# A change to a kernel

A Trainium2 kernel in Tile. Each change is traced through the code before it is run; then its result is given, and at the end why.

## The inputs

From the reference program:

~~~python
kernel_name = 'mk_flamingo_gated_d1_seqx_r8_c1d5ba'
~~~

The reference program's inputs, by name, type and shape:

~~~text
x: float32 [16, 128, 128]
ctx_768: float32 [16, 77, 96]
g_xattn: float32 [1]
g_ffn: float32 [1]
L0_xattn_Wq: float32 [128, 128]
L0_xattn_bq: float32 [128]
L0_xattn_Wkv: float32 [256, 96]
L0_xattn_bkv: float32 [256]
L0_xattn_Wo: float32 [128, 128]
L0_xattn_bo: float32 [128]
L0_ffn_Wg: float32 [4, 128, 4]
L0_ffn_bg: float32 [4, 4]
L0_ffn_W1: float32 [4, 128, 512]
L0_ffn_b1: float32 [4, 512]
L0_ffn_W2: float32 [4, 512, 128]
L0_ffn_b2: float32 [4, 128]
~~~

## The kernel

This version passes the check below. Parts that the changes do not touch are left out, as marked.

~~~python
import math
from contextlib import ExitStack
import concourse.bass as bass
import concourse.tile as tile
from concourse import mybir
from concourse._compat import with_exitstack
from concourse.bass import ds, ts
from concourse.masks import make_identity
F32 = mybir.dt.float32
I32 = mybir.dt.int32
AF = mybir.ActivationFunctionType
ALU = mybir.AluOpType
AX = mybir.AxisListType
PSUM = bass.MemoryType.PSUM
P = 128
NH = 16
DH = 8
EPS = 1e-5
PATH = [(3, 0), (3, 1), (0, 1), (0, 2), (1, 2), (3, 2)]
PAIR_AT = [1, 2, 6, 7, 11, 12]
BORDERS = {(0, 0): (1, 1), (0, 1): (0, 0), (1, 0): (3, 3), (1, 1): (2, 0), (2, 1): (4, 2)}
@with_exitstack
# ... lines 23 to 42 left out
):
    nc = tc.nc
    B, L, D = x.shape
    M, C = ctx_768.shape[1:]
    R, _, E = Wg.shape
    F = W1.shape[2]
    NF = F // P
    BB = 4
    NB = B // BB
    TB = BB * L
# ... lines 53 to 61 left out
        def __getattr__(self, name):
            f = getattr(nc.gpsimd, name)
            return lambda *a, **kw: tc.keep_in_program_order(f(*a, **kw))
    gp = Pinned()
    const = ctx.enter_context(tc.tile_pool(name="const", bufs=1))
    keep = ctx.enter_context(tc.tile_pool(name="keep", bufs=1))
    work = ctx.enter_context(tc.tile_pool(name="work", bufs=2))
    small = ctx.enter_context(tc.tile_pool(name="small", bufs=3))
    p_m = ctx.enter_context(tc.tile_pool(name="p_m", bufs=2, space=PSUM))
    scope = ExitStack()
    p_tr = scope.enter_context(tc.tile_pool(name="p_tr", bufs=2, space=PSUM))
    p_sc = scope.enter_context(tc.tile_pool(name="p_sc", bufs=2, space=PSUM))
    def banks2(name):
        return p_sc.tile([P, 2, 512], F32, tag="sc", name=name)
    def bank_tr(name):
        return p_tr.tile([P, 512], F32, tag="tr", name=name)
    def bank(name):
        return p_m.tile([P, 512], F32, tag="m", name=name)
    x_sb = keep.tile([P, B, D], F32, name="x_sb")
    ctx_sb = keep.tile([M, B, C], F32, name="ctx_sb")
    wkv_n = const.tile([P, 2, C], F32, name="wkv_n")
    wq_n = const.tile([D, D], F32, name="wq_n")
    cols_n = const.tile([E * NF, P], F32, name="cols_n")
    bqc = const.tile([P, 1], F32, name="bqc")
    wkT = const.tile([C + 1, D], F32, name="wkT")
    wvT = const.tile([C + 1, D], F32, name="wvT")
    nc.scalar.dma_start(wkv_n, Wkv.rearrange("(t p) c -> p t c", p=P))
    wg_sb = const.tile([D, R, E], F32, name="wg_sb")
# ... lines 90 to 94 left out
    ident = const.tile([P, P], F32, name="ident")
# ... lines 96 to 108 left out
    NROW = R * E + 2
    row_n = const.tile([1, NROW], F32, name="row_n")
# ... lines 111 to 115 left out
    bo_row = const.tile([1, D], F32, name="bo_row")
    nc.sync.dma_start(bo_row, bo.rearrange("(o d) -> o d", o=1))
    wo_n = const.tile([D, D], F32, name="wo_n")
    nc.sync.dma_start(wo_n, Wo)
    blk = const.tile([P, 2 * D], F32, name="blk")
    zero = const.tile([P, P], F32, name="zero")
    nc.vector.memset(zero, 0.0)
    ones = const.tile([1, P], F32, name="ones")
    nc.vector.memset(ones, 1.0)
    half = const.tile([P, BB], F32, name="half")
    nc.vector.memset(half, -0.5)
    HG = 4
    NG = NH // HG
    GW = HG * DH
    hmask = const.tile([P, HG], F32, name="hmask")
    NHALF = 2
    NT = B // NHALF
    NP = len(PATH)
    CW, ID, RW = 2 * D, 2 * D + E, 2 * D + 8
    rows = [keep.tile([P, NT, RW], F32, name=f"rows{i}") for i in range(NHALF)]
    hot = [keep.tile([P, P], F32, name=f"hot{i}") for i in range(NHALF)]
    GR = 32
    NR = P // GR
    cws = [keep.tile([P, P], F32, name=f"cws{i}") for i in range(NHALF)]
    def row(b, lo, n):
        return rows[b // NT][:, b % NT, lo : lo + n]
    akeep = ctx.enter_context(tc.tile_pool(name="akeep", bufs=1))
    MP = P // 2
    MR = M - MP
    HR = NH // 2
    HP = HG // 2
    vm = [akeep.tile([P, BB, HP * (D + 2 * DH)], F32, name=f"vm{i}") for i in range(2)]
    vr = [akeep.tile([HR * MR, BB, D], F32, name=f"vr{i}") for i in range(2)]
    nc.vector.memset(vm[0], 0.0)
    CT = 2 * MP + HR * MR
    ctxT = [akeep.tile([C + 1, BB, CT], F32, name=f"ctxT{i}") for i in range(2)]
    ctx0 = akeep.tile([C + 1, BB, M], F32, name="ctx0")
    gp.memset(ctx0[C : C + 1, :, :], 1.0)
    one = akeep.tile([P, HP, GW], F32, name="one")
# ... lines 155 to 158 left out
    one_r = akeep.tile([HR * MR, D], F32, name="one_r")
    def fill_left():
        gp.memset(one_r, 1.0)
        for base, sign in ((0, 1), (MR - 1, -1)):
            gp.affine_select(
                out=one_r, in_=one_r, compare_op=ALU.is_ge, fill=0.0, base=base,
                pattern=[[0, 2], [-sign * MR, HR], [0, DH]], channel_multiplier=sign,
            )
    wg_rows = const.tile([P, R, E, D], F32, name="wg_rows")
    W_2, W_B, WW = F, F + NF * D, F + NF * D + NF
    wall = const.tile([P, E, WW], F32, name="wall")
    dram = ctx.enter_context(tc.tile_pool(name="dram", bufs=1, space=bass.MemoryType.DRAM))
    wg_turned = dram.tile([R * E, D], F32, name="wg_turned")
    def load_experts():
        nc.sync.dma_start(wall[:, :, 0:W_2], W1.rearrange("e d f -> d e f"))
        for e in range(E):
            nc.sync.dma_start(
                wall[:, e, W_2:W_B].rearrange("p (c d) -> p c d", d=D),
                W2[e].rearrange("(c p) d -> p c d", p=P),
            )
        for g in range(NR):
            for t in range(2):
                at = g * GR + t * E
                nc.sync.dma_start(blk[at : at + E, ts(t, D)], b2)
    class Norm:
        def __init__(self, n, tag):
            self.mv = small.tile([P, n, 2], F32, tag=f"mv{tag}", name=f"mv{tag}")
            self.rstd = small.tile([P, n], F32, tag=f"rstd{tag}", name=f"rstd{tag}")
            self.n = n
        def stats(self, i, row):
            st = small.tile([P, 6], F32, tag="st", name="st")
            nc.vector.bn_stats(st, row)
            nc.vector.bn_aggr(self.mv[:, i, :], st)
        def scale(self):
            nc.vector.tensor_scalar(self.rstd, self.mv[:, :, 1], EPS, None, ALU.add)
            gp.tensor_tensor(self.rstd, self.rstd, half[:, 0 : self.n], ALU.pow)
        def apply(self, i, dst, row, eng):
            eng.tensor_scalar(
                dst, row, self.mv[:, i, 0:1], self.rstd[:, i : i + 1], ALU.subtract, ALU.mult
            )
    awork = ctx.enter_context(tc.tile_pool(name="awork", bufs=2))
    class SumNorm(Norm):
        def stats(self, i, row):
            mean, sq = self.mv[:, i, 0:1], self.mv[:, i, 1:2]
            junk = awork.tile([P, D], F32, tag="summed", name="summed")
            nc.scalar.activation(junk, row, AF.Identity, scale=1.0 / D, accum_out=mean)
            junk = awork.tile([P, D], F32, tag="summed", name="summed")
            nc.scalar.activation(junk, row, AF.Square, bias=mean, scale=-1.0, accum_out=sq)
        def scale(self):
            gp.tensor_scalar(self.rstd, self.mv[:, :, 1], 1.0 / D, EPS, ALU.mult, ALU.add)
            gp.tensor_tensor(self.rstd, self.rstd, half[:, 0 : self.n], ALU.pow)
    def mm(*args, **kw):
        nc.tensor.matmul(*args, **kw)
    def tp(*args):
        nc.tensor.transpose(*args)
    rows_b = const.tile([P, NROW], F32, name="rows_b")
    bo_b = const.tile([P, D], F32, name="bo_b")
    woT = const.tile([D, D], F32, name="woT")
    tg = const.tile([P, 2], F32, name="tg")
    NX = 6
    NPT = NP * NT
    NK = NPT + NP + 2 * NX
    num_p = const.tile([P, NT], I32, name="num_p")
    num = const.tile([P, NT], F32, name="num")
    edge = const.tile([P, 2, NT], F32, name="edge")
    tie = const.tile([P, E, E], F32, name="tie")
    steps_e = const.tile([P, 2, NP], F32, name="steps_e")
    below = const.tile([P, P], F32, name="below")
    ones_pp = const.tile([P, P], F32, name="ones_pp")
    before = const.tile([P, NK], F32, name="before")
    def routing_constants():
# ... lines 230 to 236 left out
        num_i = const.tile([P, NT], I32, name="num_i")
        g.iota(num_i, pattern=[[1, NT]], base=0, channel_multiplier=0)
        g.tensor_copy(num, num_i)
        edge_i = const.tile([P, 2, NT], I32, name="edge_i")
# ... lines 241 to 260 left out
        keys = const.tile([P, P], F32, name="keys")
        k3 = keys.rearrange("p (c t) -> p c t", t=NT)
        for at in range(E * E):
# ... lines 264 to 270 left out
        cols_k = const.tile([P, NK], F32, name="cols_k")
# ... lines 272 to 285 left out
        key_p = const.tile([P, 1], F32, name="key_p")
        nc.vector.tensor_reduce(key_p, keys, AX.X, ALU.add)
        nc.vector.tensor_scalar(before, cols_k, key_p, None, ALU.is_gt)
    curp = ctx.enter_context(tc.tile_pool(name="curp", bufs=2))
    sorted_rows = [dram.tile([NT * P, RW], F32, name=f"sorted{i}") for i in range(NHALF)]
    GATE_1, GATE_2 = 5, 10
    lgs, plans, loads = {}, {}, {}
    def after(ins, other, why):
        tc.add_manual_dep(
            ins.ins, other.ins.name,
            mybir.DependencyInfo(mybir.DependencyClass.Sync, mybir.DependencyReason.DATA),
            reason=why,
        )
    def advance(steps, n=None):
        while n is None or n > 0:
            try:
                next(steps)
            except StopIteration:
                return
            if n is not None:
                n -= 1
    def turn_rows(h, g, dst, ring=bank):
        ps = ring("ps_c")
        for j in range(BB):
            tp(ps[:, ts(j, P)], rows[h][:, g * BB + j, 0:D], ident)
        nc.scalar.copy(dst, ps)
    def turn_logits(h, g, ring=bank):
        gT = curp.tile([D, TB], F32, tag="gT", name="gT")
        turn_rows(h, g, gT, ring)
        return gT
    def logits(r, gT, ps=None):
        if ps is None:
            ps = bank("ps_lg")
        for j in range(BB):
            mm(ps[:, ts(j, E)], gT[:, ts(j, P)], wg_sb[:, r, :], start=True, stop=True)
        return ps
    def add_bg(h, r, g, ps):
        if g == 0:
            lgs[h] = small.tile([P, NT, E], F32, tag="lg", name="lg")
        nc.vector.tensor_tensor(
            lgs[h][:, ts(g, BB), :],
            ps[:, : BB * E].rearrange("p (t e) -> p t e", e=E),
            rows_b[:, ts(r, E)].unsqueeze(1).to_broadcast([P, BB, E]),
            ALU.add,
        )
    prods = {}
    def multiply(h, r, t, behind=None):
        prods[h, t] = work.tile([P, E, D], F32, tag="lp", name="lp", bufs=4)
        ins = gp.tensor_tensor(
            prods[h, t], rows[h][:, t, 0:D].unsqueeze(1).to_broadcast([P, E, D]), wg_rows[:, r],
            ALU.mult,
        )
        if behind is not None:
            after(ins, behind, "one tile for each piece of work")
    def sum_up(h, t):
        if h not in lgs:
            lgs[h] = small.tile([P, NT, E], F32, tag="lg", name="lg")
        nc.vector.tensor_reduce(lgs[h][:, t, :], prods.pop((h, t)), AX.X, ALU.add)
    def add_bg_all(h, r):
        nc.vector.tensor_tensor(
            lgs[h], lgs[h], rows_b[:, ts(r, E)].unsqueeze(1).to_broadcast([P, NT, E]), ALU.add
        )
    def gate(h, eng=nc.vector):
        lg = lgs.pop(h)
        n = NT
        d = small.tile([P, n, E, E], F32, tag="d", name="d")
# ... lines 352 to 361 left out
        top = small.tile([P, n, E], F32, tag="rank", name="rank")
# ... lines 363 to 374 left out
        mx = small.tile([P, n, 1], F32, tag="gmx", name="gmx")
# ... lines 376 to 379 left out
        dm = small.tile([P, n, E], F32, tag="dm", name="dm")
        nc.vector.tensor_tensor(dm, top, lg, ALU.mult)
        yield
        d2 = small.tile([P, n, 1], F32, tag="d2", name="d2")
# ... lines 384 to 393 left out
    def count(h):
        ps = bank("ps_n")
        mm(ps[:, :P], hot[h], ones_pp, start=True, stop=True)
        cnt = small.tile([P, P], F32, tag="cnt", name="cnt")
        nc.scalar.copy(cnt, ps[:, :P])
        return cnt
    def pairs_of(tile):
        return tile[:, NT:].rearrange("p (i n) -> p i n", i=3)[:, :, 0 : 2 * NT]
    def route(h, cnt):
        ps = bank("ps_pos")
        mm(ps[:, :NK], cnt, before, start=True, stop=False)
        mm(
            ps[:, :NPT].rearrange("p (i n) -> p i n", i=3), below, pairs_of(hot[h]),
            start=False, stop=True,
        )
        return ps
    def places(h, ps):
        pm = small.tile([P, NP, NT], F32, tag="pm", name="pm")
# ... lines 412 to 417 left out
        pos = small.tile([P, NT], F32, tag="pos", name="pos")
        nc.vector.tensor_reduce(pos, pm.rearrange("p c t -> p t c"), AX.X, ALU.add)
        pos_i = small.tile([P, NT], I32, tag="pos_i", name="pos_i")
        nc.vector.tensor_scalar(pos_i, pos, 4.0, None, ALU.mult)
        start = small.tile([P, NP + 2 * NX], F32, tag="start", name="start")
        nc.vector.tensor_copy(start, ps[:, NPT:NK])
        return pos_i, start
    def scatter(h, pos_i, t, done, behind):
        ins = nc.gpsimd.indirect_dma_start(
            out=sorted_rows[h],
            out_offset=bass.IndirectOffsetOnAxis(ap=pos_i[:, t : t + 1], axis=0),
            in_=rows[h][:, t, :],
            in_offset=None,
        )
        for other in done:
            tc.declare_no_dep(ins.ins, other.ins.name, reason="rows of their own")
        for ld in loads.get(h, []):
            after(ins, ld, "the rows before were loaded")
        if behind is not None:
            after(ins, behind, "one store for each piece of work")
        done.append(ins)
    def load(h, done):
        loads[h] = []
        for g in range(NT // BB):
            ins = nc.sync.dma_start(
                rows[h][:, ts(g, BB), :],
                sorted_rows[h].rearrange("(t p) w -> p t w", p=P)[:, ts(g, BB), :],
            )
            for st in done:
                after(ins, st, "all rows were stored")
            loads[h].append(ins)
    def plan(h, start):
        v = nc.vector
        n_e = 2 * NT
        nums = small.tile([P, n_e + NX], F32, tag="nums", name="nums")
        z = small.tile([P, NT, NP], F32, tag="z", name="z")
# ... lines 454 to 458 left out
        z2 = small.tile([P, NT, 2, NP], F32, tag="z2", name="z2")
# ... lines 460 to 468 left out
        y = small.tile([P, NX, NT - 1], F32, tag="y", name="y")
# ... lines 470 to 476 left out
        nums_i = small.tile([1, n_e + NX], I32, tag="nums_i", name="nums_i")
        v.tensor_copy(nums_i, nums[0:1, :])
        yield
        act = small.tile([P, 2, NX], F32, tag="act", name="act")
# ... lines 481 to 486 left out
        sel = small.tile([P, n_e, E], F32, tag="sel", name="sel")
# ... lines 488 to 492 left out
        selx = small.tile([P, NX, NT], F32, tag="selx", name="selx")
# ... lines 494 to 503 left out
    def take(h):
        return curp.tile([D, NT * P], F32, tag="curT", name="curT")
    def turn_half(h, g, c):
        turn_rows(h, g, c[:, ts(g, TB)])
    def turn_weights2(h):
        ps = bank("ps_cw")
        tp(ps[:, :P], cws[h], ident)
        cwT = curp.tile([P, P], F32, tag="cwT", name="cwT")
        nc.scalar.copy(cwT, ps[:, :P])
        return cwT
    def biases(cwT):
        pss = []
        for g, ps in enumerate((
            p_h.tile([P, 512], F32, tag="h", name="ps_bh"),
            p_y.tile([P, 512], F32, tag="y", name="ps_by"),
            bank("ps_b2"),
            bank("ps_b2"),
        )):
            at = slice(g * GR, (g + 1) * GR)
            mm(ps[:, : 2 * D], cwT[at, :], blk[at, :], start=True, stop=True)
            pss.append(ps)
        return pss
    def add_biases(h, g, pss):
        at = rows[h][:, ts(g, 2), 0:D]
        nc.vector.tensor_tensor(
            at, at, pss[g][:, : 2 * D].rearrange("p (t d) -> p t d", d=D), ALU.add
        )
    def keep_weights(h):
        nc.vector.tensor_copy(
            cws[h].rearrange("p (g c) -> p g c", c=GR)[:, :, 0 : 2 * E]
            .rearrange("p g (t e) -> p g t e", e=E),
            rows[h][:, :, CW:ID].rearrange("p (g t) e -> p g t e", t=2),
        )
    def piece_weights(h, sel, selx):
        cw = rows[h][:, :, CW:ID]
        w = small.tile([P, NT, 2, E], F32, tag="pw", name="pw")
# ... lines 540 to 543 left out
        pw = small.tile([P, 2 * NT], F32, tag="pws", name="pws")
        nc.vector.tensor_reduce(pw, w.rearrange("p t k e -> p (t k) e"), AX.X, ALU.add)
        wx = small.tile([P, 3, 2, NT], F32, tag="pwx", name="pwx")
# ... lines 547 to 551 left out
        pwx = small.tile([P, NX], F32, tag="pwxs", name="pwxs")
        nc.vector.tensor_reduce(pwx, wx.rearrange("p i j t -> p (i j) t"), AX.X, ALU.add)
        return pw, pwx
    def warm(n):
        ps = banks2("ps_warm")
        for _ in range(n):
            mm(ps[:, 0, :P], zero, zero, start=True, stop=True)
    junk = const.tile([1, 1], F32, name="junk")
    nc.scalar.copy(junk, zero[0:1, 0:1])
    wqT = const.tile([D, D], F32, name="wqT")
    def warm_tr(n):
        ps = bank_tr("ps_warm")
        for _ in range(n):
            mm(ps[:, :P], zero, zero, start=True, stop=True)
    def turn_wkv():
        ps = bank("ps_wkv")
        for t in range(2):
            tp(ps[:C, ts(t, P)], wkv_n[:, t, :], ident)
        for t, w in ((0, wkT), (1, wvT)):
            nc.vector.tensor_copy(
                w[0:C, :].rearrange("c (h d) -> c h d", d=DH),
                ps[:C, : 2 * D].rearrange("c (h t d) -> c t h d", t=2, d=DH)[:, t],
            )
    def turn_wq():
        ps = bank_tr("ps_wq")
        tp(ps[:, :P], wq_n, ident)
        nc.scalar.copy(wqT, ps[:, :P])
    kT = akeep.tile([D, B, M], F32, name="kT")
    qT = [akeep.tile([D, TB], F32, name=f"qT{i}") for i in range(NB)]
    norms = {}
    def norm_of(table, kind, b, n):
        norm = kind(n, f"{n}{kind.__name__[0]}")
        for j in range(n):
            table[b + j] = norm, j
    def stats_x(b):
        norm, j = norms[b]
        norm.stats(j, x_sb[:, b, :])
    def norm_x(b, eng):
        norm, j = norms[b]
        norm.apply(j, row(b, 0, D), x_sb[:, b, :], eng)
    def turn_ctx(i):
        ps = bank("ps_ct")
        for j in range(BB):
            tp(ps[:C, ts(j, M)], ctx_sb[:, i * BB + j, :], ident[:M, :M])
        if i == 0:
            nc.scalar.copy(ctx0[0:C, :, :].rearrange("c b m -> c (b m)"), ps[:C, : BB * M])
        else:
            spread_ctx(
                ctxT[i % 2][0:C, :, :], ps[:C, : BB * M].rearrange("c (b m) -> c b m", m=M)
            )
    def spread_ctx(dst, src):
        for lo, n, m0, m1 in ((0, 2, 0, MP), (2 * MP, HR, MP, M)):
            nc.scalar.copy(
                dst[:, :, lo : lo + n * (m1 - m0)].rearrange("c b (n m) -> c b n m", n=n),
                src[:, :, m0:m1].unsqueeze(2).to_broadcast([src.shape[0], BB, n, m1 - m0]),
            )
    def keys(i):
        ps = bank("ps_k")
        mm(
            ps[:, : BB * M].rearrange("d (b m) -> d b m", m=M), wkT,
            ctxT[i % 2][:, :, MP : MP + M] if i else ctx0, start=True, stop=True,
        )
        nc.scalar.copy(kT[:, ts(i, BB), :].rearrange("d b m -> d (b m)"), ps[:, : BB * M])
    xnTs = {}
    def turn_x(i, lo=0, hi=BB):
        ps = bank("ps_xt")
        for j in range(lo, hi):
            tp(ps[:, ts(j, P)], row(i * BB + j, 0, D), ident)
        at = slice(lo * P, hi * P)
        xnTs[i] = awork.tile([P, TB], F32, tag="xnT", name="xnT")
        nc.scalar.copy(xnTs[i][:, at], ps[:, at])
    def queries(i, lo=0, hi=BB):
        ps = bank("ps_q")
        at = slice(lo * P, hi * P)
        mm(ps[:, at], wqT, xnTs.pop(i)[:, at], start=True, stop=True)
        nc.scalar.activation(qT[i][:, at], ps[:, at], AF.Identity, bias=bqc)
    pss_v = {}
    def values(i, done=True):
        ps = pss_v[i] = bank("ps_v")
        for j in range(BB):
            mm(ps[:, ts(j, D)], ctxT[i % 2][:, j, 0 : 2 * MP], wvT, start=True, stop=True)
        if done:
            for j in range(BB):
                values_done(i, j, nc.scalar.copy)
    def values_done(i, j, copy):
        for k in range(2):
            copy(
                vm[i % 2][ts(k, MP), j, :]
                .rearrange("m (j n) -> m j n", j=HP)[:, :, k * DH : k * DH + D]
                .rearrange("m j (g n) -> m j g n", g=NG)[:, :, :, 0:DH],
                pss_v[i][ts(k, MP), ts(j, D)]
                .rearrange("m (g j k d) -> m k j g d", g=NG, j=HP, k=2)[:, k],
            )
    def values_left(i):
        ps = bank("ps_vr")
        for j in range(BB):
            mm(
                ps[: HR * MR, ts(j, D)], ctxT[i % 2][:, j, 2 * MP : CT], wvT,
                start=True, stop=True,
            )
        v = ps[: HR * MR, :].rearrange("m (b d) -> m b d", d=D)
        if i == 0:
            return v
        left = awork.tile([HR * MR, BB, D], F32, tag="left", name="left", bufs=1)
        nc.scalar.copy(left, v)
        values_left_done(i, left, gp)
    def values_left_done(i, v, eng):
        eng.tensor_tensor(
            vr[i % 2], v, one_r.unsqueeze(1).to_broadcast([HR * MR, BB, D]), ALU.mult
        )
    def spread_keys(b, eng=gp):
        km = awork.tile([D, HG, M], F32, tag="km", name="km")
        eng.tensor_tensor(
            km,
            kT[:, b, :].unsqueeze(1).to_broadcast([D, HG, M]),
            hmask.unsqueeze(2).to_broadcast([D, HG, M]),
            ALU.mult,
        )
        return km
    beats = []
    def scores(b, km):
        q = qT[b // BB][:, ts(b % BB, L)]
        scs = []
        for u in range(2):
            sc = banks2("sc")
            for g in range(2):
                at = slice((2 * u + g) * GW, (2 * u + g + 1) * GW)
                mm(
                    sc[:, g, : HG * M],
                    q[at, :],
                    km[at, :, :].rearrange("d h m -> d (h m)"),
                    start=True,
                    stop=True,
                )
            scs.append(sc)
        return scs
    def weights(scs, then=None):
        ex = awork.tile([P, NH * M], F32, tag="ex", name="ex")
        left = ex[:, NH * MP :].rearrange("l (h m) -> l h m", m=MR)
        d = awork.tile([P, NH, M], F32, tag="d", name="d", bufs=1)
        for u, sc in enumerate(scs):
            sv = sc[:, :, : HG * M].rearrange("l g (h m) -> l g h m", m=M)
            mx = small.tile([P, 2, HG], F32, tag="mx", name="mx")
            beats.append(nc.vector.tensor_reduce(mx, sv, AX.X, ALU.max))
            if u and then:
                then()
            nc.vector.tensor_tensor(
                d[:, ts(u, HR), :].rearrange("l (g h) m -> l g h m", h=HG),
                sv,
                mx.unsqueeze(3).to_broadcast([P, 2, HG, M]),
                ALU.subtract,
            )
            nc.scalar.activation(
                ex[:, ts(u, HR * MP)].rearrange("l (h m) -> l h m", m=MP),
                d[:, ts(u, HR), 0:MP], AF.Exp, scale=1.0 / math.sqrt(DH),
            )
        nc.scalar.activation(left, d[:, :, MP:M], AF.Exp, scale=1.0 / math.sqrt(DH))
        return ex
    def turn_weights(ex, exT, u):
        ps = bank_tr("ps_tr")
        if u < 2:
            for j in range(HR // 2):
                tp(ps[:, ts(j, L)], ex[:, ts(u * HR // 2 + j, 2 * MP)], ident)
            nc.scalar.copy(exT[:, ts(u, TB)], ps)
        else:
            for j in range(2):
                at = NH * MP + j * HR * MR
                tp(ps[: HR * MR, ts(j, L)], ex[:, at : at + HR * MR], ident)
            nc.scalar.copy(exT[: HR * MR, 2 * TB :], ps[: HR * MR, : 2 * L])
    def attend(b, exT):
        ps = bank("ps_av")
        i, j = b // BB % 2, b % BB
        for w in range(2):
            for k in range(HP + 1):
                for g in range(NG):
                    at = slice(g * GW, (g + 1) * GW)
                    if k < HP:
                        v = vm[i][:, j, k * D + g * GW : k * D + (g + 1) * GW]
                        weights, lo = one[:, k, :] if w == 0 else v, (g * HP + k) * L
                        moving = exT[:, lo : lo + L]
                    else:
                        weights = one_r[:, at] if w == 0 else vr[i][:, j, at]
                        lo = 2 * TB + g // 2 * L
                        moving = exT[: HR * MR, lo : lo + L]
                    mm(ps[at, ts(w, L)], weights, moving, start=(k == 0), stop=(k == HP))
        return ps
    def over_sums(ps):
        rs = awork.tile([D, L], F32, tag="rs", name="rs")
        nc.vector.reciprocal(rs, ps[:, 0:L])
        oT = awork.tile([D, L], F32, tag="oT", name="oT")
        beats.append(nc.vector.tensor_tensor(oT, ps[:, ts(1, L)], rs, ALU.mult))
        return oT
    def put_out(b, oT, bank):
        ps = bank("ps_o")
        mm(ps[:, :D], oT, woT, start=True, stop=True)
        nc.vector.scalar_tensor_tensor(
            row(b, D, D), ps[:, :D], tg[:, 0:1], x_sb[:, b, :],
            ALU.mult, ALU.add,
        )
    norms0 = Norm(1, "b"), Norm(1, "c"), Norm(BB - 2, "d")
    norms0[0].stats(0, x_sb[:, 0, :])
    norms0[0].scale()
    nc.vector.tensor_reduce(
        hmask, ident.rearrange("p (g k d) -> p k g d", k=HG, d=DH), AX.XY, ALU.add
    )
    fill_left()
    warm(6)
    norms0[0].apply(0, row(0, 0, D), x_sb[:, 0, :], nc.vector)
    turn_wkv()
    turn_ctx(0)
    warm_tr(1)
    turn_wq()
    turn_x(0, 0, 1)
    warm_tr(2)
    norms0[1].stats(0, x_sb[:, 1, :])
    norms0[1].scale()
    keys(0)
    warm_tr(1)
    queries(0, 0, 1)
    warm_tr(3)
    for j in range(2, BB):
        norms0[2].stats(j - 2, x_sb[:, j, :])
    norms0[2].scale()
    kms = {0: spread_keys(0, nc.vector), 1: spread_keys(1)}
    norms0[1].apply(0, row(1, 0, D), x_sb[:, 1, :], nc.vector)
    scs = scores(0, kms.pop(0))
    spread_ctx(ctxT[0], ctx0)
    turn_x(0, 1, 2)
    warm_tr(2)
    queries(0, 1, 2)
    values(0, False)
    left0 = values_left(0)
    warm_tr(3)
    ex = {0: weights(scs, lambda: values_done(0, 0, nc.scalar.copy))}
    values_left_done(0, left0, nc.vector)
    for j in range(1, BB):
        values_done(0, j, nc.vector.tensor_copy)
    for j in range(2, BB):
        norms0[2].apply(j - 2, row(j, 0, D), x_sb[:, j, :], gp)
    gp.memset(ctxT[1][C : C + 1, :, :], 1.0)
    gp.memset(blk, 0.0)
    load_experts()
    wgT = const.tile([R * E, D], F32, name="wgT")
    spread = {}
    def spread_rows():
        ps = spread[0] = bank_tr("ps_rows")
        mm(ps[:, :NROW], ones, row_n, start=True, stop=True)
        mm(ps[:, ts(1, D)], ones, bo_row, start=True, stop=True)
        tp(ps[:, 32 : 32 + E * NF], cols_n, ident[: E * NF, : E * NF])
        tp(ps[:, ts(2, D)], wo_n, ident)
        tp(ps[: R * E, ts(3, D)], wg_sb.rearrange("d r e -> d (r e)"), ident)
    def rows_done():
        ps = spread.pop(0)
        nc.vector.tensor_copy(rows_b, ps[:, :NROW])
        nc.scalar.activation(tg, rows_b[:, R * E : NROW], AF.Tanh)
# ... lines 807 to 812 left out
        )
        gp.tensor_scalar(bo_b, bo_b, tg[:, 0:1], None, ALU.mult)
        nc.sync.dma_start(wg_turned, wgT)
        nc.sync.dma_start(
            wg_rows.rearrange("p r e d -> p (r e) d"), wg_turned.unsqueeze(0).to_broadcast([P, R * E, D])
        )
    def residual(i):
        gp.tensor_tensor(
            x_sb[:, ts(i, BB), :], x_sb[:, ts(i, BB), :],
            bo_b.unsqueeze(1).to_broadcast([P, BB, D]), ALU.add,
        )
    norms1 = {}
    def stats_x1(b):
        norm, j = norms1[b]
        norm.stats(j, row(b, D, D))
        if j == norm.n - 1:
            norm.scale()
    def norm_x1(b, eng):
        norm, j = norms1[b]
        norm.apply(j, row(b, 0, D), row(b, D, D), eng)
    for b, kind, n in (
        (0, SumNorm, 4), (4, Norm, 3), (7, Norm, 1), (8, SumNorm, 4), (12, SumNorm, 2), (14, Norm, 2)
    ):
        norm_of(norms1, kind, b, n)
    for b, kind, n in ((4, Norm, 2), (6, SumNorm, 2), (8, Norm, 4), (12, SumNorm, 4)):
        norm_of(norms, kind, b, n)
    by_sums = [b for b in range(B) if type(norms1[b][0]) is SumNorm]
    extra = {b: [] for b in range(B)}
    early = {b: [] for b in range(B)}
    amid = {b: [] for b in range(B)}
    behind = {b: [] for b in range(B)}
    amid_exp = {b: [] for b in range(B)}
    constants = routing_constants()
    def spread_more():
        kms[3] = spread_keys(3)
    extra[0] += [
        lambda: turn_x(0, 2, BB), lambda: turn_ctx(1), spread_rows, lambda: queries(0, 2, BB)
    ]
    extra[1] += [lambda: keys(1)]
    amid[0] += [rows_done]
    behind[0] += [spread_more, lambda: residual(0)]
    amid[0] += [
        lambda: stats_x(6), lambda: stats_x(4), lambda: stats_x(5), lambda: norms[4][0].scale()
    ]
    behind[0] += [lambda: norm_x(4, gp), lambda: norm_x(5, gp)]
    extra[1] += [lambda: stats_x(7)]
    behind[1] += [lambda: norms[6][0].scale(), lambda: norm_x(6, gp), lambda: norm_x(7, gp), lambda: gp.memset(vm[1], 0.0)]
    extra[2] += [lambda: values_left(1), lambda: turn_x(1)]
    amid[2] += [lambda: queries(1)]
    extra[3] += [lambda: values(1)]
    behind[1] += [lambda: advance(constants, 1)]
    early[2] += [lambda: advance(constants, 2)]
    for b in (2, 5, 6):
        behind[b] += [lambda: advance(constants, 1)]
    for b, j in ((1, 8), (2, 9), (2, 10), (3, 11)):
        behind[b] += [lambda j=j: stats_x(j)]
    for b, j in ((6, 12), (7, 13), (8, 14), (8, 15)):
        amid_exp[b] += [lambda j=j: stats_x(j)]
    for i in range(2, NB):
        b = (i - 1) * BB
        at = b + i - 2
        behind[at - 1] += [
            lambda b=b: norms[b + BB][0].scale(), lambda b=b: norm_x(b + BB, gp),
            lambda b=b: norm_x(b + BB + 1, gp),
        ]
        early[at] += [lambda b=b: norm_x(b + BB + 2, gp), lambda b=b: norm_x(b + BB + 3, gp)]
        extra[b] += [lambda i=i: turn_ctx(i)]
        extra[b + 1] += [lambda i=i: keys(i), lambda i=i: values_left(i)]
        early[b + 2] += [lambda i=i: turn_x(i)]
        extra[b + 2] += [lambda i=i: queries(i)]
        extra[b + 3] += [lambda i=i: values(i)]
    for i in range(1, NB):
        extra[i * BB - 1] += [lambda i=i: residual(i)]
    for b in by_sums:
        if b < 13:
            amid_exp[b + 2] += [lambda b=b: stats_x1(b)]
    for b, js in ((5, (0, 1)), (6, (2, 3)), (7, (4, 5, 6))):
        behind[b] += [lambda j=j: norm_x1(j, gp) for j in js]
    behind[8] += [lambda: norm_x1(7, nc.vector)]
    early[B - 1] += [lambda j=j: norm_x1(j, gp) for j in range(8, 12)]
    first, stores = {}, []
    def turned0(g):
        first["gT"] = turn_logits(0, g)
    def logits0(g):
        first["lg"] = logits(0, first["gT"])
    def logits0_done(g):
        add_bg(0, 0, g, first["lg"])
    def gate0():
        first["gate"] = gate(0, gp)
        advance(first["gate"], GATE_1)
    def counted0():
        first["cnt"] = count(0)
    def routed0():
        first["ps"] = route(0, first["cnt"])
    def placed0():
        first["pos"], start = places(0, first["ps"])
        first["plan"] = plan(0, start)
    def stored0(t):
        scatter(0, first["pos"], t, stores, beats[-1])
    early[7] += [lambda: turned0(0)]
    behind[7] += [lambda: logits0(0), lambda: logits0_done(0)]
    extra[9] += [lambda: turned0(1)]
    amid[9] += [lambda: logits0(1), lambda: logits0_done(1)]
    behind[9] += [gate0]
    behind[10] += [counted0, lambda: advance(first["gate"], GATE_2 - GATE_1)]
    extra[11] += [lambda: advance(first["gate"], 1)]
    behind[11] += [lambda: advance(first["gate"]), routed0, placed0, lambda: stored0(0)]
    stores_at = {(12, 0): 1, (12, 1): 2, (12, 2): 3, (13, 0): 4, (13, 1): 5, (13, 2): 6, (14, 0): 7}
    for b in range(12, 15):
        behind[b] += [lambda: advance(first["plan"], 5)]
    def number(nums_i, i, n, top):
        return nc.values_load_multi_w_load_instructions(
            nums_i[0:1, i : i + n], engines=[mybir.EngineType.DVE], min_val=0, max_val=top,
            skip_runtime_bounds_check_because="a sum of at most one number in that range",
        )[1]
# ... lines 928 to 931 left out
    NU = len(units)
    AHEAD = 4
    state = {}
    pieces = {}
    def bring(p, i):
        h = p % NHALF
        kind, k = units[i]
        c, nums_i = state[p]["c"], state[p]["nums"]
        if kind == "tile":
            (e,) = number(nums_i, k, 1, E - 1)
            wb = work.tile([P, WW], F32, tag="wb", name="wb", bufs=AHEAD + 1)
# ... lines 943 to 945 left out
        else:
            (t,) = number(nums_i, 2 * NT + 2 * k[0] + k[1], 1, NT - 1)
            wb = wall[:, k[0] + k[1], :]
            moving = work.tile([D, P], F32, tag="cx", name="cx", bufs=len(BORDERS))
# ... lines 950 to 955 left out
    def begin():
        advance(first["plan"])
        sel, selx, nums_i = plans.pop(0)
        state[0] = {"c": take(0), "nums": nums_i, "sel": (sel, selx)}
        for i in range(2):
            bring(0, i)
    def begin_more():
        for i in range(2, AHEAD):
            bring(0, i)
        add_bg(1, 0, 0, first["lg1"])
    extra[B - 1] += [begin]
    behind[B - 1] += [begin_more]
    o = {}
    for b in range(B):
        if b + 2 < B and b + 2 not in kms:
            kms[b + 2] = spread_keys(b + 2)
        exT = awork.tile([P, 2 * TB + 2 * L], F32, tag="exT", name="exT")
        turn_weights(ex[b], exT, 0)
        for f in early[b]:
            f()
        if b + 1 < B:
            scs = scores(b + 1, kms.pop(b + 1))
        turn_weights(ex[b], exT, 1)
        turn_weights(ex.pop(b), exT, 2)
        for f in extra[b]:
            f()
        def put_before(b=b):
            if b:
                put_out(b - 1, o.pop(b - 1), bank_tr)
            for f in amid_exp[b]:
                f()
        if b + 1 < B:
            ex[b + 1] = weights(scs, put_before)
        else:
            put_before()
        if b and b - 1 not in by_sums:
            stats_x1(b - 1)
        ps_av = attend(b, exT)
        if b == B - 1:
            nc.scalar.activation(junk, zero[0:1, 0:1], AF.Gelu_apprx_tanh)
            stats_x1(13)
            gT1 = turn_logits(1, 0, bank_tr)
            turn_half(0, 0, state[0]["c"])
            first["lg1"] = logits(0, gT1, banks2("ps_lg")[:, 0, :])
            for j in (12, 13):
                norm_x1(j, gp)
        for f in amid[b]:
            f()
        o[b] = over_sums(ps_av)
        for f in behind[b]:
            f()
        n = len(beats)
        for k in range(3):
            if (b, k) in stores_at:
# ... lines 1010 to 1013 left out
    p_h = ctx.enter_context(tc.tile_pool(name="p_h", bufs=3, space=PSUM))
    p_y = ctx.enter_context(tc.tile_pool(name="p_y", bufs=3, space=PSUM))
    out_rows = out.rearrange("b l d -> (b l) d")
    stored = []
    def first_layer(pc):
        wb, moving, at = pc
        ps = p_h.tile([P, 512], F32, tag="h", name="ps_h")
        hT = work.tile([P, NF, P], F32, tag="hT", name="hT", bufs=4)
        for fc in range(NF):
            mm(ps[:, ts(fc, P)], wb[:, ts(fc, P)], moving, start=True, stop=True)
        for fc in range(NF):
            nc.scalar.activation(
                hT[:, fc, :], ps[:, ts(fc, P)], AF.Gelu_apprx_tanh,
                bias=wb[:, W_B + fc : W_B + fc + 1],
            )
        return hT
    def second_layer(pc, hT, w):
        wb, moving, at = pc
        y = p_y.tile([P, 512], F32, tag="y", name="ps_y")[:, 0:D]
        for fc in range(NF):
            mm(
                y, hT[:, fc, :], wb[:, W_2 + fc * D : W_2 + (fc + 1) * D],
                start=(fc == 0), stop=(fc == NF - 1),
            )
        return nc.vector.scalar_tensor_tensor(at, y, w, at, ALU.mult, ALU.add)
    def gated(h, t):
        res = work.tile([P, D], F32, tag="res", name="res", bufs=4)
        nc.vector.scalar_tensor_tensor(
            res, rows[h][:, t, 0:D], tg[:, 1:2], rows[h][:, t, D : 2 * D], ALU.mult, ALU.add
        )
        return res
    def finish(h, t, id_i, res=None):
        if res is None:
            res = gated(h, t)
        ins = nc.gpsimd.indirect_dma_start(
            out=out_rows,
            out_offset=bass.IndirectOffsetOnAxis(ap=id_i[:, t : t + 1], axis=0),
            in_=res,
            in_offset=None,
        )
        for other in stored:
            tc.declare_no_dep(ins.ins, other.ins.name, reason="rows of their own")
        stored.append(ins)
    late = []
    sums = []
    def phase(p, first_mid=()):
# ... lines 1060 to 1064 left out
        for i, f in enumerate(first_mid):
            mid[i].append(f)
        if r == R - 1:
            id_i = small.tile([P, NT], I32, tag="id_i", name="id_i")
            nc.vector.tensor_copy(id_i, rows[h][:, :, ID])
        def at(where, i):
            def put(f):
                where[i].append(f)
                return f
            return put
        at(mid, 0 if p else 1)(lambda: turn_half(h, 1, state[p]["c"]))
        @at(mid, 6)
        def _():
            v["cwT"] = turn_weights2(h)
        @at(mid, 10)
        def _():
            v["pss"] = biases(v["cwT"])
            add_biases(h, 0, v["pss"])
            add_biases(h, 1, v["pss"])
        at(mid, 11)(lambda: add_biases(h, 2, v["pss"]))
        at(mid, 12)(lambda: add_biases(h, 3, v["pss"]))
        if ro < R:
            s = 1
            if p:
                @at(post, 0)
                def _():
                    multiply(o, ro, NT - 1)
                    if (o, NT - 2) in prods:
                        sum_up(o, NT - 2)
                @at(post, s)
                def _():
                    sum_up(o, NT - 1)
                    add_bg_all(o, ro)
                    v["gate"] = gate(o)
                    advance(v["gate"], GATE_1)
            else:
                @at(mid, s)
                def _():
                    v["gT"] = turn_logits(o, 1)
                @at(mid, s + 1)
                def _():
                    v["lg"] = logits(ro, v["gT"])
                @at(post, s + 1)
                def _():
                    add_bg(o, ro, 1, v["lg"])
                    v["gate"] = gate(o)
                    advance(v["gate"], GATE_1)
            at(post, s + 2)(lambda: advance(v["gate"], GATE_2 - GATE_1))
            at(post, s + 3)(lambda: advance(v["gate"]))
            @at(mid, s + 3)
            def _():
                v["cnt"] = count(o)
            @at(mid, s + 4)
            def _():
                v["pos"] = route(o, v["cnt"])
            @at(post, s + 4)
            def _():
                v["pos_i"], start = places(o, v["pos"])
                v["done"] = []
                scatter(o, v["pos_i"], 0, v["done"], None)
                v["plan"] = plan(o, start)
            for t in range(1, NT):
                @at(post, s + 4 + t)
                def _(t=t):
                    scatter(o, v["pos_i"], t, v["done"], sums[-1])
                    if t == NT - 1:
                        load(o, v["done"])
            for i in range(s + 6, s + 12):
                at(post, i)(lambda: advance(v["plan"], 2))
            @at(post, s + 12)
            def _():
                advance(v["plan"])
                state[p + 1] = {"c": take(o), "nums": plans[o][2]}
            at(mid, NU - 2)(lambda: turn_half(o, 0, state[p + 1]["c"]))
            @at(post, NU - 1)
            def _():
                sel, selx, _ = plans.pop(o)
                state[p + 1]["w"] = piece_weights(o, sel, selx)
                keep_weights(o)
        if r < R - 1:
            if p:
# ... lines 1146 to 1148 left out
                ):
                    at(post, i)(lambda t=t: multiply(h, r + 1, t))
                    at(post, k)(lambda t=t: sum_up(h, t))
            else:
                for t in range(NT - 1):
                    at(post, 13 + t)(lambda t=t: multiply(h, r + 1, t))
                    if t < NT - 2:
                        at(post, 15 + t)(lambda t=t: sum_up(h, t))
        for i, u in enumerate(units):
            pc = pieces.pop((p, i))
            hT = first_layer(pc)
            for f in mid[i]:
                f()
            while late:
                late.pop()()
            for f in post[i]:
                f()
# ... lines 1166 to 1168 left out
            def second(pc=pc, hT=hT, i=i, kind=u[0], k=u[1]):
                if kind == "border":
                    k = 2 * k[0] + k[1]
                w = state[p]["w"][kind == "border"][:, k : k + 1]
                if i == NU - 1 and r == R - 1:
                    second_layer((pc[0], pc[1], v["res"]), hT, v["w"])
                    finish(h, NT - 1, id_i, v["res"])
                    return
                sums.append(second_layer(pc, hT, w))
                if r == R - 1:
                    n = i - NT - len(BORDERS)
                    done = {-1: 0, 0: 1, 1: 4, 2: 2, 3: 5, 4: 3, 5: 6}
                    if n in done:
                        finish(h, done[n], id_i)
                    elif i == NU - 2:
                        v["res"] = gated(h, NT - 1)
                        v["w"] = small.tile([P, 1], F32, tag="wl", name="wl")
# ... lines 1186 to 1190 left out
    def put_last():
        put_out(B - 1, o.pop(B - 1), bank)
        stats_x1(B - 1)
        state[0]["w"] = piece_weights(0, *state[0].pop("sel"))
        keep_weights(0)
    def norm_last():
        for b in (14, 15):
            norm_x1(b, nc.vector)
# ... lines 1199 to 1202 left out
_INS = [
# ... lines 1204 to 1207 left out
_OUTS = [((16, 128, 128), "float32")]
def kernel(**inputs):
# ... lines 1210 to 1216 left out
    for name in _INS:
        a = _np.ascontiguousarray(inputs[name])
        arrays[f"in_{name}_dram"] = a
        args.append(nc.dram_tensor(f"in_{name}_dram", a.shape, _mybir.dt.from_np(a.dtype), kind="ExternalInput").ap())
    for i, (shape, dtype) in enumerate(_OUTS):
        dt = _mybir.dt.from_np(_np.dtype(dtype))
        args.append(nc.dram_tensor(f"out_{i}_dram", shape, dt, kind="ExternalOutput").ap())
# ... lines 1224 to 1229 left out
~~~

## The check

Each version is built for the chip and then run in the instruction-level simulator with its race detector on. The run must end, and the outputs must be finite and agree with the reference within bounds. A version can fail by a data race, a semaphore race, a deadlock, NaN or inf, wrong values, a read of memory that it has not written, or a refusal by the build. The simulator fills memory that was never written with NaN and refuses most reads of bytes that still belong to an earlier tile. Tile gives a tile its slot at its first write; tiles of one tag take their slots in the order in which the code first writes them, while other ready work may be reordered; a deadlock over slots is found when the kernel is built. The race detector takes semaphore waits and drains, with what follows from them, as order. Queue order serves between TensorE's matmuls and transposes, except in the row-tile case below; on another engine it does not order a compute instruction's write after an earlier compute instruction's read, whatever the distance. It also counts as data races, when nothing orders them, two engines on one PSUM bank and 32-partition quadrant, reads included; two matmuls from different row tiles of one tiling mode into one bank and quadrant; and two Pool instructions in which different Q7 cores both read or both write the same 16 partitions, the cores being counted from each operand's start partition. A wait on an engine's compute instruction covers its earlier compute instructions. Most reads of SBUF or PSUM bytes last written under another tensor's name are refused, padding included.

## Change 1, to the kernel above

~~~diff
--- before.py
+++ after.py
@@ -580,7 +580,7 @@
     qT = [akeep.tile([D, TB], F32, name=f"qT{i}") for i in range(NB)]
     norms = {}
     def norm_of(table, kind, b, n):
-        norm = kind(n, f"{n}{kind.__name__[0]}")
+        norm = kind(n, f"{len(table)}_{b}")
         for j in range(n):
             table[b + j] = norm, j
     def stats_x(b):
@@ -589,29 +589,32 @@
     def norm_x(b, eng):
         norm, j = norms[b]
         norm.apply(j, row(b, 0, D), x_sb[:, b, :], eng)
-    def turn_ctx(i):
+    def turn_ctx(i, put=None):
         ps = bank("ps_ct")
         for j in range(BB):
             tp(ps[:C, ts(j, M)], ctx_sb[:, i * BB + j, :], ident[:M, :M])
+        src = ps[:C, : BB * M].rearrange("c (b m) -> c b m", m=M)
         if i == 0:
-            nc.scalar.copy(ctx0[0:C, :, :].rearrange("c b m -> c (b m)"), ps[:C, : BB * M])
+            nc.scalar.copy(ctx0[0:C, :, :], src)
+        elif put:
+            put(lambda: spread_ctx(ctxT[i % 2][0:C, :, :], src))
         else:
-            spread_ctx(
-                ctxT[i % 2][0:C, :, :], ps[:C, : BB * M].rearrange("c (b m) -> c b m", m=M)
-            )
+            spread_ctx(ctxT[i % 2][0:C, :, :], src)
     def spread_ctx(dst, src):
         for lo, n, m0, m1 in ((0, 2, 0, MP), (2 * MP, HR, MP, M)):
             nc.scalar.copy(
                 dst[:, :, lo : lo + n * (m1 - m0)].rearrange("c b (n m) -> c b n m", n=n),
                 src[:, :, m0:m1].unsqueeze(2).to_broadcast([src.shape[0], BB, n, m1 - m0]),
             )
-    def keys(i):
+    def keys(i, put=None):
         ps = bank("ps_k")
         mm(
             ps[:, : BB * M].rearrange("d (b m) -> d b m", m=M), wkT,
             ctxT[i % 2][:, :, MP : MP + M] if i else ctx0, start=True, stop=True,
         )
-        nc.scalar.copy(kT[:, ts(i, BB), :].rearrange("d b m -> d (b m)"), ps[:, : BB * M])
+        def done():
+            nc.scalar.copy(kT[:, ts(i, BB), :].rearrange("d b m -> d (b m)"), ps[:, : BB * M])
+        put(done) if put else done()
     xnTs = {}
     def turn_x(i, lo=0, hi=BB):
         ps = bank("ps_xt")
@@ -620,29 +623,32 @@
         at = slice(lo * P, hi * P)
         xnTs[i] = awork.tile([P, TB], F32, tag="xnT", name="xnT")
         nc.scalar.copy(xnTs[i][:, at], ps[:, at])
-    def queries(i, lo=0, hi=BB):
+    def queries(i, lo=0, hi=BB, put=None):
         ps = bank("ps_q")
         at = slice(lo * P, hi * P)
         mm(ps[:, at], wqT, xnTs.pop(i)[:, at], start=True, stop=True)
-        nc.scalar.activation(qT[i][:, at], ps[:, at], AF.Identity, bias=bqc)
+        def done():
+            nc.scalar.activation(qT[i][:, at], ps[:, at], AF.Identity, bias=bqc)
+        put(done) if put else done()
     pss_v = {}
-    def values(i, done=True):
+    def values(i, put=None):
         ps = pss_v[i] = bank("ps_v")
         for j in range(BB):
             mm(ps[:, ts(j, D)], ctxT[i % 2][:, j, 0 : 2 * MP], wvT, start=True, stop=True)
-        if done:
-            for j in range(BB):
-                values_done(i, j, nc.scalar.copy)
-    def values_done(i, j, copy):
-        for k in range(2):
-            copy(
-                vm[i % 2][ts(k, MP), j, :]
-                .rearrange("m (j n) -> m j n", j=HP)[:, :, k * DH : k * DH + D]
-                .rearrange("m j (g n) -> m j g n", g=NG)[:, :, :, 0:DH],
-                pss_v[i][ts(k, MP), ts(j, D)]
-                .rearrange("m (g j k d) -> m k j g d", g=NG, j=HP, k=2)[:, k],
-            )
-    def values_left(i):
+        if put:
+            put(lambda: values_done(i, nc.scalar.copy))
+    def values_done(i, copy):
+        src = pss_v.pop(i).rearrange("m (b g j k d) -> m j k b g d", b=BB, g=NG, j=HP, k=2)
+        dst = vm[i % 2].rearrange("m b (j n) -> m j b n", j=HP)
+        for j in range(HP):
+            for k in range(2):
+                at = ts(k, MP)
+                copy(
+                    dst[at, j, :, k * DH : k * DH + D]
+                    .rearrange("m b (g n) -> m b g n", g=NG)[:, :, :, 0:DH],
+                    src[at, j, k],
+                )
+    def values_left(i, put=None):
         ps = bank("ps_vr")
         for j in range(BB):
             mm(
@@ -652,9 +658,11 @@
         v = ps[: HR * MR, :].rearrange("m (b d) -> m b d", d=D)
         if i == 0:
             return v
-        left = awork.tile([HR * MR, BB, D], F32, tag="left", name="left", bufs=1)
-        nc.scalar.copy(left, v)
-        values_left_done(i, left, gp)
+        def done():
+            left = awork.tile([HR * MR, BB, D], F32, tag="left", name="left", bufs=1)
+            nc.scalar.copy(left, v)
+            values_left_done(i, left, gp)
+        put(done) if put else done()
     def values_left_done(i, v, eng):
         eng.tensor_tensor(
             vr[i % 2], v, one_r.unsqueeze(1).to_broadcast([HR * MR, BB, D]), ALU.mult
@@ -779,13 +787,12 @@
     turn_x(0, 1, 2)
     warm_tr(2)
     queries(0, 1, 2)
-    values(0, False)
+    values(0)
     left0 = values_left(0)
     warm_tr(3)
-    ex = {0: weights(scs, lambda: values_done(0, 0, nc.scalar.copy))}
+    ex = {0: weights(scs)}
     values_left_done(0, left0, nc.vector)
-    for j in range(1, BB):
-        values_done(0, j, nc.vector.tensor_copy)
+    values_done(0, nc.vector.tensor_copy)
     for j in range(2, BB):
         norms0[2].apply(j - 2, row(j, 0, D), x_sb[:, j, :], gp)
     gp.memset(ctxT[1][C : C + 1, :, :], 1.0)
@@ -831,10 +838,13 @@
         norm, j = norms1[b]
         norm.apply(j, row(b, 0, D), row(b, D, D), eng)
     for b, kind, n in (
-        (0, SumNorm, 4), (4, Norm, 3), (7, Norm, 1), (8, SumNorm, 4), (12, SumNorm, 2), (14, Norm, 2)
+        (0, SumNorm, 1), (1, Norm, 1), (2, SumNorm, 1), (3, Norm, 1), (4, Norm, 3), (7, Norm, 1),
+        (8, SumNorm, 4), (12, SumNorm, 2), (14, Norm, 2),
     ):
         norm_of(norms1, kind, b, n)
-    for b, kind, n in ((4, Norm, 2), (6, SumNorm, 2), (8, Norm, 4), (12, SumNorm, 4)):
+    for b, kind, n in (
+        (4, Norm, 2), (6, SumNorm, 2), (8, Norm, 4), (12, SumNorm, 2), (14, Norm, 2)
+    ):
         norm_of(norms, kind, b, n)
     by_sums = [b for b in range(B) if type(norms1[b][0]) is SumNorm]
     extra = {b: [] for b in range(B)}
@@ -859,33 +869,37 @@
     behind[1] += [lambda: norms[6][0].scale(), lambda: norm_x(6, gp), lambda: norm_x(7, gp), lambda: gp.memset(vm[1], 0.0)]
     extra[2] += [lambda: values_left(1), lambda: turn_x(1)]
     amid[2] += [lambda: queries(1)]
-    extra[3] += [lambda: values(1)]
+    copies = []
+    put = copies.append
+    extra[3] += [lambda: values(1, put)]
     behind[1] += [lambda: advance(constants, 1)]
     early[2] += [lambda: advance(constants, 2)]
-    for b in (2, 5, 6):
+    early[3] += [lambda: advance(constants, 1)]
+    for b in (5, 6):
         behind[b] += [lambda: advance(constants, 1)]
-    for b, j in ((1, 8), (2, 9), (2, 10), (3, 11)):
+    for b, j in ((1, 8), (2, 9), (2, 10), (3, 11), (6, 14), (7, 15)):
         behind[b] += [lambda j=j: stats_x(j)]
-    for b, j in ((6, 12), (7, 13), (8, 14), (8, 15)):
+    for b, j in ((6, 12), (8, 13)):
         amid_exp[b] += [lambda j=j: stats_x(j)]
     for i in range(2, NB):
         b = (i - 1) * BB
         at = b + i - 2
+        if i == NB - 1:
+            behind[at - 1] += [lambda b=b: norms[b + BB + 2][0].scale()]
         behind[at - 1] += [
             lambda b=b: norms[b + BB][0].scale(), lambda b=b: norm_x(b + BB, gp),
             lambda b=b: norm_x(b + BB + 1, gp),
         ]
         early[at] += [lambda b=b: norm_x(b + BB + 2, gp), lambda b=b: norm_x(b + BB + 3, gp)]
-        extra[b] += [lambda i=i: turn_ctx(i)]
-        extra[b + 1] += [lambda i=i: keys(i), lambda i=i: values_left(i)]
+        extra[b] += [lambda i=i: turn_ctx(i, put)]
+        extra[b + 1] += [lambda i=i: keys(i, put if i < NB - 1 else None), lambda i=i: values_left(i, put)]
         early[b + 2] += [lambda i=i: turn_x(i)]
-        extra[b + 2] += [lambda i=i: queries(i)]
-        extra[b + 3] += [lambda i=i: values(i)]
+        extra[b + 2] += [lambda i=i: queries(i, put=put)]
+        extra[b + 3] += [lambda i=i: values(i, put)]
     for i in range(1, NB):
         extra[i * BB - 1] += [lambda i=i: residual(i)]
-    for b in by_sums:
-        if b < 13:
-            amid_exp[b + 2] += [lambda b=b: stats_x1(b)]
+    for b, at in ((0, 2), (2, 4), (8, 10), (9, 12), (10, 13), (11, 13), (12, 14)):
+        amid_exp[at] += [lambda b=b: stats_x1(b)]
     for b, js in ((5, (0, 1)), (6, (2, 3)), (7, (4, 5, 6))):
         behind[b] += [lambda j=j: norm_x1(j, gp) for j in js]
     behind[8] += [lambda: norm_x1(7, nc.vector)]
@@ -982,8 +996,9 @@
         def put_before(b=b):
             if b:
                 put_out(b - 1, o.pop(b - 1), bank_tr)
-            for f in amid_exp[b]:
+            for f in copies + amid_exp[b]:
                 f()
+            copies.clear()
         if b + 1 < B:
             ex[b + 1] = weights(scs, put_before)
         else:
~~~

### Trace

1. Hunks in order.
 - `norm_of`: tags of `mv`/`rstd` in `small` become `f"{len(table)}_{b}"`.
 - `turn_ctx`, `keys`, `queries`, `values`, `values_left`: optional `put` defers the copies out of their `m` bank (`p_m`, bufs=2).
 - `turn_ctx(0)`: copy as `[C, BB, M]`.
 - `values_done`: loops over (j, k) with all four batches per copy, into `vm`.
 - Prologue: `values(0)`, `weights(scs)` with no `then`, and `values_done(0, nc.vector.tensor_copy)` on VectorE.
 - Norm tables: `norms1` splits 0..3 into four singles, `norms` splits 12..15 in two.
 - Schedule: `copies`/`put`; constants step moved from `behind[2]` to `early[3]`; stats and `scale` moved; explicit `stats_x1` list.
 - `put_before` runs `copies + amid_exp[b]`, then clears.

2. Tags. For `norms`, `len(table)` runs 0, 2, 4, 8, 10, giving `0_4`, `2_6`, `4_8`, `8_12`, `10_14`. For `norms1` it gives `0_0`, `1_1`, `2_2`, `3_3`, `4_4`, `7_7`, `8_8`, `12_12`, `14_14`. All 14 differ, and none equals `b`, `c`, `d`. Every norm therefore owns its slot, so no long-lived `mv` waits for another. The growth is a few small tiles of at most 32 bytes times three bufs, around 1.5 KiB. The total is not formed here.

3. `values_done` indices. The bank is 512 wide: b=4, g=4, j=2, k=2 leaves d=8. `src[at, j, k]` is [64, 4, 4, 8] at column b·128+g·32+j·16+k·8+d. `vm` is 2·(128+16)=288 wide, so n=144. The target column is j·144+k·8+g·32+d. The old code, for batch b, sliced `k * DH : k * DH + D` of the same 144 block and took `0:DH` of each 32, with source g·32+j·16+k·8+d. For j=1, k=1, g=3, d=7 both give target 144+8+96+7=255 and source 96+16+8+7=127. `attend` reads `k * D + g * GW` onward: 128+96=224..255, offset 31 in the group, which is head offset 16+8+7. The mapping is identical. The slice end for j=1, k=1 is 136 of 144, inside the block. The other columns stay zero from the memsets.

4. Operand legality there. Each side is one partition dim plus three free dims, starting at partition 0 or 64, fp32. ScalarE and VectorE may read PSUM by the Trainium skill's PSUM page, and the output is SBUF. The old copy also had three free dims, (j, g, d), within the four-dimensional operand layout. `turn_ctx(0)` now uses shape [C, 4, M] on both sides with the same element order. These close.

5. Does `vm` get overwritten too early, or written too late? `values(1, put)` is in `extra[3]`; its copy runs in `put_before(3)`, writing `vm[1]`, while `attend(3)` reads `vm[0]` (3//4%2=0). `attend(4)` comes later. For i=2, `extra[7]` writes `vm[0]`; its last old reader was `attend(3)`, and `attend(7)` reads `vm[1]`. For i=3, `extra[11]` writes `vm[1]`, and `attend(11)` reads `vm[0]`. `pss_v.pop(i)` is used once per i, with i=0 popped by the prologue.

6. Do deferred writes of `ctxT`, `kT`, `qT` and `vr` come before their readers in code order?
 - `turn_ctx(2, put)`: `extra[4]`, copied in `put_before(4)`; `keys(2)` reads `ctxT[0]` in `extra[5]`.
 - `keys(2, put)`: `kT` 8..11 written in `put_before(5)`; first reader is `spread_keys(8)` at the head of b=6.
 - `queries(2, put=put)`: `qT[2]` in `put_before(6)`; `scores(8, ...)` is called at b=7.
 - `values_left(2, put)`: `vr[0]` in `put_before(5)`, read by `attend(8)`; `attend(5)` reads `vr[1]`.
 - For i=3: `turn_ctx` at 8, `keys` immediate in `extra[9]` ahead of `spread_keys(12)` at b=10, `queries` at 10 ahead of `scores(12)` at b=11. `values_left(3)` writes `vr[1]` at 9, after `attend(7)`.
 Every reader follows its writer, so the dependency tracking sees a read after the write.

7. Can three live `m` tiles block one another? The deferral keeps a bank until `put_before`. In `extra[5]`, `keys(2, put)` and `values_left(2, put)` hold both slots. The next `m` tile must not be first written ahead of the copies: `extra[5]` holds nothing else, `put_out` takes `bank_tr`, and then `copies` run. `attend(5)` asks for its bank afterwards. The previous `ps_av` is freed by `over_sums` at the end of b=4, which needs neither new tile.
 In `extra[9]` the list is `keys(3, None)`, `values_left(3, put)`, `turned0(1)`. The third tile, `ps_c`, reuses the bank of `keys`, freed by its immediate `nc.scalar.copy`, and only one bank is held. `put if i < NB - 1 else None` closes this.
 In `extra[4]`, `[6]`, `[7]`, `[8]`, `[10]`, `[11]` and `[3]` one bank is held. `turn_x` in `early[6]` and `turned0(0)` in `early[7]` copy at once.
 The prologue holds `ps_v` and `ps_vr` together, and both VectorE readers precede `turn_x(0, 2, BB)`. No `m` tile lies between them, because `warm_tr` uses `tr` and `weights` uses none.

8. Engine cycles from the deferral. In `weights`, `then()` runs after the second max and before the second subtract. The ScalarE copies need PE products issued in `extra[b]`, ahead of them. `put_out(b-1)` needs `oT` of the previous beat. The Pool op of `values_left_done` needs `left`, written just before it; `left` is bufs=1, and its previous reader was four beats earlier. No instruction here needs a later one.

9. Closure names. `put_before` evaluates `copies + amid_exp[b]` before clearing, and no deferred function appends. The lambdas in `turn_ctx` and `values` capture call locals. The schedule lambdas bind `i=i` and read one fixed `put`. `def put(f)` in `phase` is local. In `for b, at in (...)` the lambdas bind `b=b` and never use `at`. The calls `queries(0, 0, 1)` and `queries(1)` still fit the signature. At b=15 `put_before()` is called directly.

10. Norms of x: is every `scale` behind all its stats? `norms[8]`: stats at `behind[1]`, `[2]`, `[2]`, `[3]`; the stats of 11 are appended to `behind[3]` before the loop adds `scale`. `norms[12]`: 12 at `amid_exp[6]`, 13 at `amid_exp[8]`, scale in `behind[8]`. `norms[14]`: 14 at `behind[6]`, 15 at `behind[7]`, scale added for i=3 at `behind[8]` with b+BB+2=14. `norm_x(14)` and `norm_x(15)` run in `early[9]`. `residual(3)` changes `x_sb` only in `extra[11]`.

11. Norms of x1. `by_sums` is 0, 2, 8..13. The explicit list covers 0, 2, 8, 9, 10, 11, 12, and b=15 calls `stats_x1(13)`. The others go through `if b and b - 1 not in by_sums`: 1, 3, 4..7, 14; `put_last` does 15. Each value is written by an earlier `put_out`: for instance row 11 at `put_before(12)`, stats at 13. Scales trigger at j=n-1: singles at once, 8..11 at b=13 before `early[15]`, and 12/13 at b=15 before `norm_x1` of 12 and 13. Rows 0..3 are normalised in `behind[5]` and `[6]`, after their stats. None is missing or doubled.

12. Constants. Old steps: 1+2+3=6. New: 1+2+1+2=6, still ending in `behind[6]`. The moved step shifts past the head of b=3. The generator body is partly left out, so only the count and sequence are confirmed.

13. Weighing. No fault was found in indices, stats coverage or bank occupancy. The riskiest new access is the deferred `ps_k`/`ps_vr` pair in `extra[5]` holding both `m` slots. It closes because `put_out` takes `bank_tr` and `copies` run before `attend` asks for a bank. What remains is the unsummed SBUF growth and the unseen lines. The forecast is a pass.

Verdict before the run: it passes the check (chance of passing: 89 in 100).

### Result

The version passed the check. It also gave the right result on a Trainium2 chip.

## Why change 1 passed

A near version deadlocked:

~~~text
DeadlockException: Deadlock detected!
Tile ps_c_1291 (needed by I-1292, InstMatmult from kernel.py::213) is waiting for a slot of tag 'm' of pool 'p_m' (bufs=2); all of that tag's slots are held by ps_k_1283, ps_vr_1285.
If the tiles on a line above must be live at the same time, raise bufs= for their tag or give some of them another tag.
  line 1239, in kernel: with _tile.TileContext(nc) as tc:
~~~

From that version to this one:

~~~diff
--- before.py
+++ after.py
@@ -893,5 +893,5 @@
         early[at] += [lambda b=b: norm_x(b + BB + 2, gp), lambda b=b: norm_x(b + BB + 3, gp)]
         extra[b] += [lambda i=i: turn_ctx(i, put)]
-        extra[b + 1] += [lambda i=i: keys(i, put), lambda i=i: values_left(i, put)]
+        extra[b + 1] += [lambda i=i: keys(i, put if i < NB - 1 else None), lambda i=i: values_left(i, put)]
         early[b + 2] += [lambda i=i: turn_x(i)]
         extra[b + 2] += [lambda i=i: queries(i, put=put)]
~~~

The place most easily broken is b=9. `p_m` has `bufs=2`, and `extra[9]` runs `keys(3, ...)`, `values_left(3, put)` and `turned0(1)`, each taking an `m` tile: `ps_k`, `ps_vr`, `ps_c`. A deferred copy out of a bank runs only in `put_before`, at `for f in copies + amid_exp[b]`, after all of `extra[9]`.

In the near version both `keys` and `values_left` deferred. `ps_k` and `ps_vr` held both slots, and `turned0(1)` needed a third for its transposes. The code writes the freeing copies after the transposes that wait for the slot. The message names this set: `ps_c_1291` waits, and "all of that tag's slots are held by ps_k_1283, ps_vr_1285". The two-slot rule comes from that message and `bufs=2`.

The passing line is `keys(i, put if i < NB - 1 else None)`. With `NB` = 4, i=3 gives `None`, so `put(done) if put else done()` copies `ps_k` at once. `ps_c` can take that slot while `ps_vr` stays held.

At b=5 both still defer, but `extra[5]` holds only those two calls. `put_out(b - 1, ..., bank_tr)` uses another pool, and `attend(5)` asks for its bank after the copies.

The trace in hindsight. Step 7 decided it: it found the three tiles of `extra[9]` and closed them with the differing line, `put if i < NB - 1 else None`. Step 8 is false in one detail: "its previous reader was four beats earlier". `left` is used by `values_left(1)` in `extra[2]`, then at `put_before(5)` and `put_before(9)`, so the gap is three beats for i=2 and four for i=3. The pass settles the open SBUF growth of step 2 and the unseen generator body of step 12. Step 13 ranked `extra[5]` as riskiest; the near version's run shows that `extra[9]`, with its third `m` tile, is the tighter place.

To carry over. When copies out of PSUM tiles are deferred to a later hook, list for every beat each first write of that tag up to the hook, including calls appended elsewhere such as `turned0(1)`, and compare the tiles still held with `bufs`.
